# A change to a kernel

A Trainium2 kernel in Tile for eight cores. Each change is traced through the code before it is run; then its result is given, and at the end why.

## The inputs

From the reference program:

~~~python
kernel_name = 'mk_conv_preact_d2_conv_nhwc768_r4_5d087d'
~~~

The reference program's inputs, by name, type and shape, before any split over the cores:

~~~text
x: bfloat16 [16, 32, 32, 192]
L0_conv_w_qkv: bfloat16 [576, 192]
L0_conv_b_qkv: bfloat16 [576]
L0_conv_w_proj: bfloat16 [192, 192]
L0_conv_b_proj: bfloat16 [192]
L0_conv_rel_pos_h: bfloat16 [63, 16]
L0_conv_rel_pos_w: bfloat16 [63, 16]
L1_conv_registers: bfloat16 [16, 192]
L1_conv_qkv_w: bfloat16 [576, 192]
L1_conv_qkv_b: bfloat16 [576]
L1_conv_out_w: bfloat16 [192, 192]
L1_conv_out_b: bfloat16 [192]
~~~

## The kernel

This version passes the check below. Parts that the changes do not touch are left out, as marked.

~~~python
import numpy as np
import ml_dtypes
import concourse.bass as bass
from concourse import mybir
from concourse.libnrt import PhysicalAddress
from concourse.replica_groups import get_dma_mask_from_physical, logical_to_physical_core_id
BF = mybir.dt.bfloat16
F32 = mybir.dt.float32
I32 = mybir.dt.int32
ALU = mybir.AluOpType
EXP = mybir.ActivationFunctionType.Exp
AXX = mybir.AxisListType.X
SQR = mybir.ActivationFunctionType.Square
LN = mybir.ActivationFunctionType.Ln
IDN = mybir.ActivationFunctionType.Identity
NEG = -1e30
S = 1024
SCALE = 0.25
OFF = 34.0
RMAX, RMIN, BMAX = 1e25, 1e-30, 80.0
GOOD = 128
def input_shard_spec():
    return {"x": (("core_a", "core_b", "hbm"), None, None, None)}
def _wstart(i):
    return min(max(i - 3, 0), 25)
def _qrange(k0, k1):
    qs = [i for i in range(32) if _wstart(i) < k1 and _wstart(i) + 7 > k0]
    return qs[0], qs[-1] + 1
def _consts():
# ... lines 30 to 67 left out
    for hh in range(4):
        vbc[hh * 32:(hh + 1) * 32, :, 1, hh, :] = 1
    return dict(
        oh0=oh0.astype(bf), ohbd=ohbd.reshape(64, 4 * S).astype(bf), qm=qm.reshape(64, S).astype(bf),
        fc=fc, bc=bc.astype(bf), ident=np.eye(128, dtype=np.float32).astype(bf), vbc=vbc.reshape(128, 1024).astype(bf),
    )
def kernel(tc, ins, outs):
    nc = tc.nc
    out = outs[0]
    x = ins["x"]
    C = {k: nc.inline_tensor(v, name="cst_" + k) for k, v in _consts().items()}
    with (
# ... lines 80 to 82 left out
    ):
        def psc(i, n=3):
            return pp.tile([128, n, 512], F32, name=f"sc{n}{i}", tag=f"sc{n}{i}", offset=i * n * 2048)
        def pacc():
            b = l1s["banks"][l1s["a"] % len(l1s["banks"])]
            l1s["a"] += 1
            return pp.tile([128, 512], F32, name=f"acc{b}", tag=f"acc{b}", offset=b * 2048)
        def po():
            return pp.tile([128, 8, 17], F32, name="ops", tag="ops", offset=6 * 2048)
        side = {"banks": [7, 3, 4, 5], "i": 0}
        def _bank():
            b = side["banks"][side["i"] % len(side["banks"])]
            side["i"] += 1
            return b
        def pside():
            b = _bank()
            return pp.tile([128, 512], F32, name=f"side{b}", tag=f"side{b}", offset=b * 2048)
        def pside_bf():
            b = _bank()
            return pp.tile([128, 1024], BF, name=f"sidebf{b}", tag=f"sidebf{b}", offset=b * 2048)
        evs = {"pat": "V", "i": 0}
        def evac(dst, src_):
            e = evs["pat"][evs["i"] % len(evs["pat"])]
            evs["i"] += 1
            if e == "A":
                nc.scalar.activation(dst, src_, IDN)
            else:
                nc.vector.tensor_copy(dst, src_)
        def phase(banks, pat):
            side["banks"], side["i"] = banks, 0
            evs["pat"], evs["i"] = pat, 0
        nc.scalar.preload_act_table_set("natural_log_exp_and_others")
        xf = x.rearrange("b h w c -> b (h w) c")
        def load_x(i, eng, anchor=None):
            t = wp.tile([128, 8, 192], BF, name="xnat", bufs=1)
            if anchor is not None:
                late(t[0:1, 0, 0:1], anchor)
            eng.dma_start(out=t[:], in_=xf[i].rearrange("(p t) c -> p t c", t=8))
            return t
        def wnat_load(w, order, e0, e1, anchor=None):
            t = wp.tile([128, 5, 192], BF, name="wnat", bufs=1)
            if anchor is not None:
                late(t[0:1, 0, 0:1], anchor)
                late(t[64:65, 0, 0:1], anchor)
                late(t[0:1, 3, 0:1], anchor)
            a, b = (0, 192) if order == "qk" else (192, 0)
            e0.dma_start(out=t[0:64, 0:3, :], in_=w[a:a + 192, :].rearrange("(g c) i -> c g i", g=3))
            e1.dma_start(out=t[64:128, 0:3, :], in_=w[b:b + 192, :].rearrange("(g c) i -> c g i", g=3))
            e0.dma_start(out=t[0:96, 3:5, :], in_=w[384:576, :].rearrange("(g c) i -> c g i", g=2))
            return t
        def wt_bias(wt, b, order, eng):
            v = wt[96:97, 0:384].rearrange("p (g s c) -> p g s c", g=3, s=2)
            a, k = (0, 1) if order == "qk" else (1, 0)
            eng.dma_start(out=v[:, :, a, :], in_=b[0:192].rearrange("(o g c) -> o g c", o=1, g=3))
            eng.dma_start(out=v[:, :, k, :], in_=b[192:384].rearrange("(o g c) -> o g c", o=1, g=3))
            eng.dma_start(out=wt[96:97, 384:576], in_=b[384:576].rearrange("(o c) -> o c", o=1))
        def wt_make(wnat, pre, wt):
            for h in range(2):
                ps = pside_bf()
                for ch in range(5):
                    n, o = (128, ch * 128) if ch < 3 else (96, 384 + (ch - 3) * 96)
                    nc.tensor.transpose(ps[0:96, o:o + n], wnat[0:n, ch, h * 96:h * 96 + 96], ident[0:n, 0:n])
                if pre == "wt0" and h == 1:
                    nc.scalar.activation(wt[h][0:96, :], ps[0:96, 0:576], IDN)
                else:
                    evac(wt[h][0:96, :], ps[0:96, 0:576])
        x_nat0 = load_x(0, nc.sync)
        identt = cpool.tile([128, 128], BF, name="ident")
        nc.scalar.dma_start(out=identt[:], in_=C["ident"][:, :])
        ident = identt[:]
        wn0 = wnat_load(ins["L0_conv_w_qkv"], "qk", nc.scalar, nc.sync)
        fc = cpool.tile([128, 112], F32, name="fc")
        nc.sync.dma_start(out=fc[:], in_=C["fc"][:, :])
        hmask, hm16, hone, g96, hdel = fc[:, 0:4], fc[:, 4:8], fc[:, 8:12], fc[0:96, 12:108], fc[:, 108:112]
        rn = cpool.tile([63, 2, 16], BF, name="rn")
        for w, nm in enumerate("hw"):
            nc.gpsimd.dma_start(out=rn[:, w, :], in_=ins[f"L0_conv_rel_pos_{nm}"][:, :])
        wt0 = [cpool.tile([96 + h, 576], BF, name=f"wt0{h}") for h in range(2)]
        wt_bias(wt0[1], ins["L0_conv_b_qkv"], "qk", nc.gpsimd)
        bc = cpool.tile([128, 832], BF, name="bc")
        def late(t, src_):
            nc.gpsimd.tensor_copy(t, src_)
        wm = [cpool.tile([128, 128], BF, name=f"wm{g}") for g in range(3)]
        for g in range(3):
            nc.gpsimd.memset(wm[g][:], 0.0)
        nhalf = cpool.tile([96, 2], F32, name="nhalf")
        nc.gpsimd.memset(nhalf[:], -0.5)
        bd = [cpool.tile([128, 63, 4], BF, name=f"bd{w}") for w in range(2)]
        for w in range(2):
            nc.gpsimd.memset(bd[w][:], 0.0)
        def gn_stats(xT, pool_pow, sums=None):
            st = wp.tile([96, 2, 2, 6], F32, name="st")
            mv = wp.tile([96, 3, 2], F32, name="mv")
            if sums is not None:
                nc.vector.memset(mv[:, 2, 1:2], 0.0)
                nc.vector.tensor_single_scalar(mv[:, 0:2, 1], sums[:], 1.0 / S, op=ALU.mult)
            for h in range(2 if sums is None else 1):
                for n in range(2):
                    nc.vector.bn_stats(out=st[:, h, n, :], in_=xT[h][:, n * 512:(n + 1) * 512])
                nc.vector.bn_aggr(out=mv[:, 0:2, h], in_=st[:, h].rearrange("p a b -> p (a b)"))
            nh = 2 if sums is None else 1
            nc.vector.tensor_mul(mv[:, 2, 0:nh], mv[:, 0, 0:nh], mv[:, 0, 0:nh])
            ps = pside()
            nc.tensor.matmul(ps[0:96, 0:6], lhsT=g96, rhs=mv[:].rearrange("p a b -> p (a b)"), start=True, stop=True)
            gp = ps[0:96, 0:6].rearrange("p (a b) -> p a b", a=3)
            mean = wp.tile([96, 2], F32, name="mean")
            nc.vector.tensor_copy(mean[:], gp[:, 0, :])
            var = wp.tile([96, 2], F32, name="var")
# ... lines 191 to 193 left out
            rs = wp.tile([96, 2], F32, name="rs")
            if pool_pow:
                nc.gpsimd.tensor_tensor(rs[:], var[:], nhalf[:], ALU.pow)
            else:
                with tc.high_priority():
                    nc.scalar.activation(rs[:], var[:], LN)
                    nc.scalar.activation(rs[:], rs[:], EXP, scale=-0.5)
            return rs, mean
        def group_norm(xT, perm, pool_pow=True, sums=None):
            xn = [wp.tile([96 + h, S], BF, name=f"xn{h}", tag=f"xn{h}", bufs=2) for h in range(2)]
            nc.gpsimd.memset(xn[1][96:97, :], 1.0)
            rs, mean = gn_stats(xT, pool_pow, sums)
            for n in range(4 if perm else 2):
                for h in range(2):
                    w = 256 if perm else 512
                    dst, src_ = xn[h][0:96, n * w:(n + 1) * w], xT[h][0:96, n * w:(n + 1) * w]
                    if perm:
                        dst = dst.rearrange("p (c a b) -> p c a b", c=8, a=8)
                        src_ = src_.rearrange("p (a c b) -> p c a b", a=8, c=8)
                    nc.vector.tensor_scalar(out=dst, in0=src_, scalar1=mean[:, h:h + 1],
                                            scalar2=rs[:, h:h + 1], op0=ALU.subtract, op1=ALU.mult)
            return xn
        def big(nm, shape):
            return wp.tile(shape, BF, name=nm, tag="big", bufs=10)
        def big_pair(anchor):
            K4 = big("K4", [128, 4, S])
            if anchor is not None:
                late(K4[0:1, 0, 0:1], anchor)
            nc.sync.dma_start(out=K4[0:64], in_=C["oh0"][:, :].unsqueeze(1).to_broadcast([64, 4, S]))
            Q4 = big("Q4", [128, 4, S])
            return Q4, K4
        def to_xT(i, x_nat):
            xT = [cpool.tile([96, S], BF, name=f"xT{i}{h}") for h in range(2)]
            for h in range(2):
                ps = pside_bf()
                for t in range(8):
                    nc.tensor.transpose(ps[0:96, t * 128:(t + 1) * 128], x_nat[:, t, h * 96:h * 96 + 96], ident)
                evac(xT[h][:].rearrange("p (q t) -> p t q", t=8), ps[0:96, :].rearrange("p (t q) -> p t q", t=8))
            return xT
        def l0_rel(src, Q4, h0):
            rel = []
            for w in range(2):
                rt = wp.tile([128, S], BF, name=f"rt{w}", bufs=1)
                for n in range(2):
                    ps = pside()
                    for a in range(16):
                        q = n * 16 + a
                        rhs = src[:, q * 32:(q + 1) * 32] if w == 0 else src[:, q::32]
                        nc.tensor.matmul(ps[:, a * 32:(a + 1) * 32], lhsT=bd[w][:, 31 - q:63 - q, :].rearrange("p j h -> p (j h)"),
                                         rhs=rhs, start=True, stop=True)
                    if w == 0:
                        evac(rt[:, n * 512:(n + 1) * 512], ps[:])
                    else:
                        evac(rt[:].rearrange("p (a b) -> p a b", b=32)[:, :, n * 16:n * 16 + 16],
                             ps[:].rearrange("p (b a) -> p a b", b=16))
                rel.append(rt)
            for hh in range(h0, 4):
                for w in range(2):
                    nc.sync.dma_start(out=Q4[w * 32:(w + 1) * 32, hh, :], in_=rel[w][hh::4, :])
        def l0_group(g, xn, Q4, K4, first):
            stg = wp.tile([128, S], BF, name="stg", bufs=2)
            q2 = wp.tile([128, S], BF, name="q2", bufs=1)
            for n in range(2):
                ps = pside()
                for h in range(2):
                    nc.tensor.matmul(ps[:], lhsT=wt0[h][:, g * 128:(g + 1) * 128],
                                     rhs=xn[h][:, n * 512:(n + 1) * 512], start=h == 0, stop=h == 1)
                nc.vector.tensor_copy(stg[:, n * 512:(n + 1) * 512], ps[:])
                if first:
                    nc.scalar.activation(q2[:, n * 512:(n + 1) * 512], ps[:], SQR)
                if first:
                    if n == 0:
                        kmx2 = wp.tile([128, 2], F32, name="kmx2", bufs=1)
                    nc.vector.tensor_reduce(out=kmx2[64:128, n:n + 1], in_=stg[64:128, n * 512:(n + 1) * 512],
                                            axis=mybir.AxisListType.X, op=ALU.max, apply_absolute_value=True)
            kmx = wp.tile([128, 1], F32, name="kmx")
            if first:
                nc.vector.tensor_tensor(out=kmx[0:64, :], in0=kmx2[64:128, 0:1], in1=kmx2[64:128, 1:2], op=ALU.max)
            else:
                nc.vector.tensor_reduce(out=kmx[64:128, :], in_=stg[64:128, :], axis=mybir.AxisListType.X,
                                        op=ALU.max, apply_absolute_value=True)
            if first:
                nc.vector.tensor_scalar(out=wm[g][0:64, 0:128:32], in0=hm16[0:64, :], scalar1=kmx[0:64, :], scalar2=kmx[0:64, :],
                                        op0=ALU.mult, op1=ALU.mult)
                mi = wp.tile([97, S], I32, name="mif", bufs=1)
            else:
                nc.vector.tensor_mul(kmx[0:64, :], kmx[64:128, :], kmx[64:128, :])
                nc.vector.tensor_scalar(out=wm[g][0:64, 0:4], in0=hm16[0:64, :], scalar1=kmx[0:64, :], scalar2=None, op0=ALU.mult)
                nc.vector.tensor_tensor(out=q2[:], in0=stg[:], in1=stg[:], op=ALU.mult)
                mrow = wp.tile([4, S], BF, name="mrow", bufs=1)
            rows = 97 if first else 4
# ... lines 285 to 287 left out
            for n in range(2):
                ps = pside()
                nc.tensor.matmul(ps[:], lhsT=wm[g][:], rhs=q2[:, n * 512:(n + 1) * 512], start=True, stop=True)
                if first:
                    m = mi[:, n * 512:(n + 1) * 512]
                else:
                    mit = wp.tile([4, 512], I32, name="mi", bufs=1)
# ... lines 295 to 301 left out
            if first:
# ... lines 303 to 306 left out
                for hh in range(4):
                    R = 96 if hh < 2 else 64
                    nc.vector.tensor_scalar(out=K4[64:128, hh, :], in0=stg[64:128, :], scalar1=hmask[64:128, hh:hh + 1],
                                            scalar2=hone[64:128, hh:hh + 1], op0=ALU.mult, op1=ALU.add)
                    for c0, c1 in ((0, 512), (512, S)) if hh == 0 else ((0, S),):
                        nc.vector.tensor_scalar(out=Q4[R:R + 1, hh, c0:c1], in0=mi[32 * hh:32 * hh + 1, c0:c1].bitcast(F32), scalar1=-1.0,
                                                scalar2=OFF, op0=ALU.mult, op1=ALU.add)
            else:
                nc.gpsimd.tensor_copy(Q4[64:128], stg[0:64, :].unsqueeze(1).to_broadcast([64, 4, S]))
                nc.sync.dma_start(out=Q4[96:97, 0:2, :], in_=mrow[0:2, :])
                nc.sync.dma_start(out=Q4[64:65, 2:4, :], in_=mrow[2:4, :])
                for hh in range(4):
                    nc.vector.tensor_scalar(out=K4[64:128, hh, :], in0=stg[64:128, :], scalar1=hmask[64:128, hh:hh + 1],
                                            scalar2=hone[64:128, hh:hh + 1], op0=ALU.mult, op1=ALU.add)
            if first:
                for w in range(2):
                    for n in range(2):
                        ps = pside()
                        for a in range(16):
                            q = n * 16 + a
                            rhs = stg[:, q * 32:(q + 1) * 32] if w == 0 else stg[:, q::32]
                            nc.tensor.matmul(ps[0:32, a * 32:(a + 1) * 32], lhsT=bd[w][:, 31 - q:63 - q, 0], rhs=rhs, start=True, stop=True)
                        dq = Q4[w * 32:(w + 1) * 32, 0, :]
                        if w == 0:
                            evac(dq[:, n * 512:(n + 1) * 512], ps[0:32, :])
                        else:
                            evac(dq.rearrange("p (a b) -> p a b", b=32)[:, :, n * 16:n * 16 + 16],
                                 ps[0:32, :].rearrange("p (b a) -> p a b", b=16))
            l0_rel(stg, Q4, 1 if first else 0)
            return stg
        def l0_v(i, xn):
            va = cpool.tile([128, 8, 12, 17], BF, name=f"va{i}")
            nc.gpsimd.memset(va[:, :, :, 16:17], 1.0)
            for t in range(0, 8, 2):
                ps = pside()
                for u in range(2):
                    for h in range(2):
                        nc.tensor.matmul(ps[:, u * 192:(u + 1) * 192], lhsT=xn[h][:, (t + u) * 128:(t + u + 1) * 128],
                                         rhs=wt0[h][:, 384:576], start=h == 0, stop=h == 1)
                evac(va[:, t:t + 2, :, 0:16], ps[:, 0:384].rearrange("p (t h c) -> p t h c", t=2, h=12))
            return va
        l0s = {"pend": [], "units": [], "o": None, "c": 0}
        def l0_pv():
            chunk, P = l0s["pend"].pop(0)
            for j, (h, t, n, Q4, K4, va, osb, recs) in enumerate(chunk):
                if t == 0 and n == 0:
                    l0s["o"] = po()
                o = l0s["o"]
                for b in range(4):
                    qt = n * 4 + b
                    nc.tensor.matmul(o[:, qt, :], lhsT=P[:, j, b * 128:(b + 1) * 128], rhs=va[:, t, h, :],
                                     start=t == 0 and qt == 0, stop=t == 7 and qt == 7, skip_group_check=True)
                if t == 7 and n == 1:
                    nc.vector.reciprocal(recs[:, h, :], o[:, :, 16])
                    nc.vector.tensor_tensor(
                        out=osb[:, :, h * 16:(h + 1) * 16], in0=o[:, :, 0:16],
                        in1=recs[:, h, :].unsqueeze(2).to_broadcast([128, 8, 16]), op=ALU.mult)
        def l0_chunk(n, nb=3):
            chunk = l0s["units"][:n]
            del l0s["units"][:n]
            ps = psc(l0s["c"] % 2, nb)
            l0s["c"] += 1
            for j, (h, t, nn, Q4, K4, va, osb, recs) in enumerate(chunk):
                nc.tensor.matmul(ps[:, j, :], lhsT=K4[:, h % 4, t * 128:(t + 1) * 128],
                                 rhs=Q4[:, h % 4, nn * 512:(nn + 1) * 512], start=True, stop=True)
            P = wp.tile([128, 3, 512], BF, name="P", bufs=4)
            nc.scalar.activation(P[:, 0:n], ps[:, 0:n], EXP)
            l0s["pend"].append((chunk, P))
            if len(l0s["pend"]) > 2:
                l0_pv()
        def l0_attn(g, Q4, K4, va, osb, recs, run=True):
            l0s["units"] += [(g * 4 + hh, t, n, Q4, K4, va, osb, recs) for hh in range(4) for t in range(8) for n in range(2)]
            while run and len(l0s["units"]) >= 3:
                l0_chunk(3)
        def l0_out_half(h, osb, oT):
            if h == 0:
                oT += [wp.tile([96 + u, S], BF, name=f"oT{u}", bufs=1) for u in range(2)]
                nc.gpsimd.memset(oT[1][96:97, :], 1.0)
            ps = pside_bf()
            for t in range(8):
                nc.tensor.transpose(ps[0:96, t * 128:(t + 1) * 128], osb[:, t, h * 96:h * 96 + 96], ident)
            for n in range(2):
                evac(oT[h][0:96, n * 512:(n + 1) * 512], ps[0:96, n * 512:(n + 1) * 512])
        def l0_proj(oT, xT, wp0, eng):
            x1T = [wp.tile([96, S], BF, name=f"x1T{h}", bufs=2) for h in range(2)]
            for co in range(2):
                for n in range(2):
                    ps = pside()
                    sl = slice(n * 512, (n + 1) * 512)
                    if eng == "A":
                        nc.tensor.matmul(ps[0:96, :], lhsT=ident[0:96, 0:96], rhs=xT[co][:, sl], start=True, stop=False)
                    for h in range(2):
                        nc.tensor.matmul(ps[0:96, :], lhsT=wp0[h][:, co * 96:(co + 1) * 96],
                                         rhs=oT[h][:, sl], start=h == 0 and eng != "A", stop=h == 1)
                    if eng == "A":
                        nc.scalar.activation(x1T[co][:, sl], ps[0:96, :], IDN)
                    else:
                        nc.vector.tensor_add(x1T[co][:, sl], ps[0:96, :], xT[co][:, sl])
            return x1T
        def l1_alloc(anchor):
            QL, KB, VB = [], [], []
            for g in range(3):
                q = wp.tile([128, S], BF, name=f"ql{g}", bufs=2)
                late(q[0:1, 0:1], anchor)
                nc.sync.dma_start(out=q[0:64, :], in_=C["qm"][:, :])
                kb = big("kb", [128, 4, S])
                late(kb[0:1, 0, 0:1], anchor)
                nc.sync.dma_start(out=kb[0:64], in_=C["ohbd"][:, :].rearrange("p (r k) -> p r k", r=4))
                vb = big("vb", [128, 4, 8, 128])
                late(vb[0:1, 0, 0, 0:1], anchor)
                nc.sync.dma_start(out=vb[:].rearrange("p r c k -> p r (c k)"), in_=C["vbc"][:, :].unsqueeze(1).to_broadcast([128, 4, S]))
                QL.append(q)
                KB.append(kb)
                VB.append(vb)
            return QL, KB, VB
        def l1_prep(i, x1T, k1, T):
            QL, KB, VB = T
            sts = []
            xn = group_norm(x1T, True)
            vn = wp.tile([128, 8, 192], BF, name="vn", bufs=1)
            for g in range(3):
                st = wp.tile([128, S], BF, name="st1", bufs=3)
                sts.append(st)
                for n in range(2):
                    ps = pside()
                    for h in range(2):
                        nc.tensor.matmul(ps[:], lhsT=k1["wt"][h][:, g * 128:(g + 1) * 128],
                                         rhs=xn[h][:, n * 512:(n + 1) * 512], start=h == 0, stop=h == 1)
                    evac(st[:, n * 512:(n + 1) * 512], ps[:])
                    for r in (2 * n, 2 * n + 1):
                        nc.vector.tensor_copy(
                            QL[g][64:128, r * 256:(r + 1) * 256].rearrange("p (a c b) -> p c a b", a=8, c=8),
                            st[64:128, r * 256:(r + 1) * 256].rearrange("p (c a b) -> p c a b", c=8, a=8))
                    nc.vector.tensor_tensor(
                        out=KB[g][64:128, 2 * n:2 * n + 2, :].rearrange("p r (c h k) -> p (r c) h k", c=8, h=4),
                        in0=st[0:64, n * 512:(n + 1) * 512].rearrange("p (c k) -> p c k", k=32).unsqueeze(2).to_broadcast([64, 16, 4, 32]),
                        in1=bc[0:64, 128:256].rearrange("p (o h k) -> p o h k", o=1, h=4).to_broadcast([64, 16, 4, 32]), op=ALU.mult)
                if g == 0:
                    for t in range(0, 8, 2):
                        ps = pside()
                        for u in range(2):
                            for h in range(2):
                                nc.tensor.matmul(ps[:, u * 192:(u + 1) * 192], lhsT=xn[h][:, (t + u) * 128:(t + u + 1) * 128],
                                                 rhs=k1["wt"][h][:, 384:576], start=h == 0, stop=h == 1)
                        evac(vn[:, t:t + 2, :], ps[:, 0:384].rearrange("p (t c) -> p t c", t=2))
                for hh in range(4):
                    for cq in range(4):
                        eng = nc.vector if cq < 2 else nc.gpsimd
                        eng.tensor_copy(
                            VB[g][hh * 32:(hh + 1) * 32].rearrange("p r (j q) k -> p (r j) q k", q=4)[:, :, cq, hh * 16:(hh + 1) * 16],
                            vn[cq * 32:(cq + 1) * 32, :, g * 64 + hh * 16:g * 64 + (hh + 1) * 16])
                yield
            k1["st", i] = sts
        def l1_check(i, sts, kreg):
            mx = wp.tile([128, 3], F32, name="mx1", bufs=1)
            for g in range(3):
                nc.vector.tensor_reduce(out=mx[:, g:g + 1], in_=sts[g][:], axis=AXX, op=ALU.max, apply_absolute_value=True)
            pr = wp.tile([64, 2, 3], F32, name="pr1", bufs=1)
            nc.vector.tensor_copy(pr[:, 0, :], mx[64:128, :])
            nc.vector.tensor_tensor(out=pr[:, 1, :], in0=mx[0:64, :], in1=kreg[:], op=ALU.max)
            nc.vector.tensor_tensor(out=pr[:, 1, :], in0=pr[:, 1, :], in1=pr[:, 0, :], op=ALU.mult)
            ps = pside()
            nc.tensor.matmul(ps[0:4, 0:3], lhsT=hmask[0:64, :], rhs=pr[:, 1, :], start=True, stop=True)
            nc.vector.tensor_single_scalar(okl[:, i * 3:i * 3 + 3], ps[0:4, 0:3], BMAX, op=ALU.is_le)
        okt = cpool.tile([128, 8], F32, name="okt")
        nc.gpsimd.memset(okt[:], 1.0)
        okr, okl = okt[:, 0:2], okt[0:4, 2:8]
        okall = cpool.tile([128, 8, 8], F32, name="okall")
        def l0_check(i):
            mm = wp.tile([128, 2], F32, name="mm", bufs=1)
            rv = recs[i][:].rearrange("p a b -> p (a b)")
            nc.vector.tensor_reduce(out=mm[:, 0:1], in_=rv, axis=AXX, op=ALU.max)
            nc.vector.tensor_reduce(out=mm[:, 1:2], in_=rv, axis=AXX, op=ALU.min)
            nc.vector.tensor_single_scalar(mm[:, 0:1], mm[:, 0:1], RMAX, op=ALU.is_le)
            nc.vector.scalar_tensor_tensor(out=okr[:, i:i + 1], in0=mm[:, 1:2], scalar=RMIN, in1=mm[:, 0:1],
                                           op0=ALU.is_ge, op1=ALU.mult)
        def good_count():
            lo = cpool.tile([128, 1], F32, name="lo")
            nc.vector.tensor_reduce(out=lo[:], in_=okall[:].rearrange("p a b -> p (a b)"), axis=AXX, op=ALU.min)
            one = cpool.tile([128, 1], F32, name="one")
            nc.gpsimd.memset(one[:], 1.0)
            ps = pside()
            nc.tensor.matmul(ps[0:1, 0:1], lhsT=one[:], rhs=lo[:], start=True, stop=True)
            cnt = cpool.tile([1, 1], I32, name="cnt")
            nc.vector.tensor_copy(cnt[:], ps[0:1, 0:1])
            return cnt
        fs = nc.dram_tensor("fs", [2, 2, 128, 768], BF)
        def slow_heads(g, qt, kt, va, osb, rk, vr):
            for hh in range(4):
                h = g * 4 + hh
                with tc.For_i(0, 8) as qb:
                    lhs = wp.tile([128, 128], BF, name="slhs", bufs=1)
# ... lines 499 to 502 left out
                    mx = wp.tile([128, 2], F32, name="smx", bufs=1)
# ... lines 504 to 510 left out
                    P = wp.tile([128, S], BF, name="sP", tag="stg", bufs=2)
                    nc.scalar.activation(P[:], ps[:].rearrange("p a b -> p (a b)"), EXP, bias=mx[:, 0:1])
                    if rk is not None:
                        Pr = wp.tile([128, 16], BF, name="sPr", bufs=1)
# ... lines 515 to 518 left out
                    PT = wp.tile([128, S], BF, name="sPT", tag="q2", bufs=1)
                    nc.vector.tensor_copy(PT[:], pt[:])
                    if rk is not None:
                        pt = pside_bf()
                        nc.tensor.transpose(pt[0:16, 0:128], Pr[:], ident)
                        PTr = wp.tile([16, 128], BF, name="sPTr", bufs=1)
# ... lines 525 to 531 left out
                    rec = wp.tile([128, 1], F32, name="srec", bufs=1)
                    nc.vector.reciprocal(rec[:], o[:, 16:17])
                    nc.vector.tensor_scalar(out=osb[:, bass.ds(qb, 1), h * 16:(h + 1) * 16].rearrange("p o c -> p (o c)"),
                                            in0=o[:, 0:16], scalar1=rec[:], scalar2=None, op0=ALU.mult)
        def slow_v(xn, wt, va):
            for t in range(0, 8, 2):
                ps = pside()
                for u in range(2):
                    for h in range(2):
                        nc.tensor.matmul(ps[:, u * 192:(u + 1) * 192], lhsT=xn[h][:, (t + u) * 128:(t + u + 1) * 128],
                                         rhs=wt[h][:, 384:576], start=h == 0, stop=h == 1)
                nc.vector.tensor_copy(va[:, t:t + 2, :, 0:16], ps[:, 0:384].rearrange("p (t h c) -> p t h c", t=2, h=12))
            return va
        def slow_qk(g, xn, wt):
            st = wp.tile([128, S], BF, name="sst", tag="stg", bufs=2)
            for n in range(2):
                ps = pside()
                for h in range(2):
                    nc.tensor.matmul(ps[:], lhsT=wt[h][:, g * 128:(g + 1) * 128],
                                     rhs=xn[h][:, n * 512:(n + 1) * 512], start=h == 0, stop=h == 1)
                nc.vector.tensor_copy(st[:, n * 512:(n + 1) * 512], ps[:])
            return st
        def slow_image(i, k1, wp0, va0, osb0, K4, Q4):
            xs = wp.tile([128, 8, 192], BF, name="xnat", bufs=1)
            nc.sync.dma_start(out=xs[:], in_=xf[bass.ds(i, 1)].rearrange("o (p t) c -> (o p) t c", t=8))
            xT = []
            for h in range(2):
                t_ = wp.tile([96, S], BF, name="sxT", tag="st1", bufs=3)
# ... lines 560 to 585 left out
            vr = wp.tile([16, 12, 17], BF, name="svr", bufs=1)
            nc.gpsimd.memset(vr[:, :, 16:17], 1.0)
            nc.vector.tensor_copy(vr[:, :, 0:16], ps[0:16, 0:192].rearrange("p (h c) -> p h c", h=12))
            for g in range(3):
# ... lines 590 to 594 left out
                q1 = wp.tile([128, S], BF, name="sq1", tag="rt0", bufs=1)
# ... lines 596 to 598 left out
            oA = wp.tile([128, S], BF, name="soA", tag="rt1", bufs=1)
            oB = wp.tile([128, S], BF, name="soB", tag="q2", bufs=1)
# ... lines 601 to 606 left out
            for half in range(2):
                fo = final_out(half, oA[:, half * 512:(half + 1) * 512], oB[0:65, half * 512:(half + 1) * 512], x1T, k1, "slow")[0]
                nc.sync.dma_start(out=fs[bass.ds(i, 1), half].rearrange("o p c -> (o p) c"), in_=fo[:])
        def slow_path(bad, k1, wp0, va0, osb0):
            K4, Q4 = big("sK4", [128, 4, S]), big("sQ4", [128, 4, S])
            with tc.If(bad):
                with tc.For_i(0, 2) as i:
                    slow_image(i, k1, wp0, va0, osb0, K4, Q4)
                with tc.collective(replica_groups=[list(range(8))], shared_outs=[e[:, :, :] for e in every2], sems=5) as cc:
                    cc.wait_entry_barrier(synchronizes=[e[:, :, :] for e in every2])
                    send_to_0(cc, [(k, fs[i, half][:, c0:c0 + n]) for k, (i, half, c0, n) in enumerate(slots)], every2)
        l1s = {"a": 0, "banks": [7], "nb": 3, "lag": 1}
        pend1 = []
        def l1_flush(k1):
            pieces, P = pend1.pop(0)
            for kind, u, acc, a in pieces:
# ... lines 623 to 626 left out
                else:
# ... lines 628 to 632 left out
                    if last:
                        m = u["modes"][g]
                        dst = u["oA"][g * 64:(g + 1) * 64] if g < 2 else u["oB"][0:64]
                        if m:
                            rc = wp.tile([64, 512], F32, name="rc", bufs=2)
                            nc.vector.reciprocal(rc[:, 0:m], acc[64:128, 0:m])
                        if m < 512:
                            rca = wp.tile([64, 512], F32, name="rca", tag="rc", bufs=2)
# ... lines 641 to 648 left out
        def l1_drain(k1):
            while pend1:
                l1_flush(k1)
        def l1_attn(half, T, k1, modes, done):
            QL, KB, VB = T
            oA = wp.tile([128, 512], BF, name="oA", bufs=2)
            oB = wp.tile([65, 512], BF, name="oB", bufs=2)
            nc.gpsimd.memset(oB[64:65, :], 1.0)
            for g in range(3):
# ... lines 658 to 688 left out
                for b0 in range(0, len(banks), nb):
# ... lines 690 to 692 left out
                    P = wp.tile([128, 3, 512], BF, name="P1", tag="P", bufs=4)
# ... lines 694 to 722 left out
        slots = [(0, 0, 0, 768), (0, 1, 0, 768), (1, 0, 0, 768), (1, 1, 0, 384), (1, 1, 384, 384)]
        every = [nc.dram_tensor(f"every{k}", [8, 128, sl[3]], BF) for k, sl in enumerate(slots)]
        every2 = [nc.dram_tensor(f"slow{k}", [8, 128, sl[3]], BF) for k, sl in enumerate(slots)]
        def out_rows(k, r0, r1):
            i, half, c0, n = slots[k]
            o = ov[i][r0:r1, half * 512:(half + 1) * 512, :]
            if n == 768:
                return o.rearrange("r s c -> r (s c)")
            return o.rearrange("r (p t) c -> r p (t c)", t=4)[:, :, c0:c0 + n]
        def send_to_0(cc, items, every, stores=None):
            stores = [k for k, _ in items] if stores is None else stores
            engs = [mybir.EngineType.Pool, mybir.EngineType.SP]
# ... lines 735 to 739 left out
                def store(k):
                    total = sum(
                        bin(get_dma_mask_from_physical(logical_to_physical_core_id(arm.logical + j, arm.node_id_4), dst)).count("1")
                        for j in range(1, 8))
                    cc.wait_inc(cc.sems[k], total, acquire=[every[k][1:8, :, :]])
                    src_ = every[k][1:8, :, :]
                    if slots[k][3] == 768:
                        src_ = src_.rearrange("r p c -> r (p c)")
                    nc.sync.dma_start(out=out_rows(k, 1, 8), in_=src_)
# ... lines 749 to 765 left out
        def final_out(half, oA, oB, x1T, k1, mode=""):
            if mode == "slow":
                fo = [wp.tile([128, 768], BF, name="sfo", tag="mif", bufs=1)]
            elif mode == "last":
                fo = [wp.tile([128, 384], BF, name="foa", tag="fo", bufs=4), wp.tile([128, 384], BF, name="fob", tag="wnat", bufs=1)]
            else:
                fo = [wp.tile([128, 768], BF, name="fo", bufs=4)]
# ... lines 773 to 791 left out
        xT0 = [cpool.tile([96, S], BF, name=f"xT0{h}") for h in range(2)]
        sums = cpool.tile([96, 2], F32, name="sums")
        for h in range(2):
# ... lines 795 to 800 left out
            else:
                nc.scalar.activation(dst, src_, IDN, accum_out=sums[:, 0:1])
                sq = wp.tile([96, S], BF, name="sqs", tag="q2", bufs=1)
                nc.scalar.activation(sq[:], xT0[h][:], SQR, accum_out=sums[:, 1:2])
        wt_make(wn0, "wt0", wt0)
        xnA = group_norm(xT0, False, False, sums)
        rrep = cpool.tile([63, 2, 4, 16], BF, name="rrep")
        nc.gpsimd.tensor_copy(rrep[:], rn[:].unsqueeze(2).to_broadcast([63, 2, 4, 16]))
        ps = pside_bf()
# ... lines 810 to 815 left out
        osb = [cpool.tile([128, 8, 192], BF, name=f"osb{i}") for i in range(2)]
        recs = [cpool.tile([128, 12, 8], F32, name=f"recs{i}") for i in range(2)]
        QK = big_pair(None)
        evs["pat"] = "A"
        stg = l0_group(0, xnA, *QK, True)
        phase([6, 7], "A")
        va0 = l0_v(0, xnA)
        phase([7], "V")
        anchor = stg[0:1, 0:1]
        late(bc[0:1, 0:1], anchor)
        nc.sync.dma_start(out=bc[:], in_=C["bc"][:, :])
        l0_attn(0, *QK, va0, osb[0], recs[0])
        for g in (1, 2):
            QK = big_pair(anchor)
            stg = l0_group(g, xnA, *QK, False)
            anchor = stg[0:1, 0:1]
            l0_attn(g, *QK, va0, osb[0], recs[0])
        x_nat1 = load_x(1, nc.sync, anchor)
        xT1 = to_xT(1, x_nat1)
        xnB = group_norm(xT1, False)
        for g in range(3):
            QK = big_pair(anchor)
            stg = l0_group(g, xnB, *QK, False)
            anchor = stg[0:1, 0:1]
            if g == 0:
                va1 = l0_v(1, xnB)
            l0_attn(g, *QK, va1, osb[1], recs[1], g < 2)
            if g == 0:
                anchorL1 = (anchor, stg[96:97, 0:1])
        anchor, anchor1 = anchorL1
        pn = cpool.tile([96, 2, 192], BF, name="pn")
        late(pn[0:1, 0, 0:1], anchor)
        nc.gpsimd.dma_start(out=pn[:], in_=ins["L0_conv_w_proj"].rearrange("(a p) c -> p a c", p=96))
        wp0 = [cpool.tile([96 + h, 192], BF, name=f"wp0{h}") for h in range(2)]
        for h in range(2):
# ... lines 851 to 853 left out
            evac(wp0[h][0:96, :], ps[0:96, 0:192])
        late(wp0[1][96:97, 0:1], anchor1)
        nc.gpsimd.dma_start(out=wp0[1][96:97, :], in_=ins["L0_conv_b_proj"].rearrange("(o c) -> o c", o=1))
        k1 = {}
        wn1 = wnat_load(ins["L1_conv_qkv_w"], "kq", nc.gpsimd, nc.gpsimd, anchor)
        k1["wt"] = [cpool.tile([96 + h, 576], BF, name=f"wt1{h}") for h in range(2)]
        wt_make(wn1, "wt1", k1["wt"])
        for c0 in (0, 64, 384):
            late(k1["wt"][1][96:97, c0:c0 + 1], anchor1)
        wt_bias(k1["wt"][1], ins["L1_conv_qkv_b"], "kq", nc.gpsimd)
        rvm = bc[:, 256:448]
        on = cpool.tile([96, 2, 192], BF, name="on")
        late(on[0:1, 0, 0:1], anchor)
        nc.gpsimd.dma_start(out=on[:], in_=ins["L1_conv_out_w"].rearrange("(a p) c -> p a c", p=96))
        k1["woA"] = cpool.tile([128, 192], BF, name="woA")
        k1["woB"] = cpool.tile([65, 192], BF, name="woB")
        ps = pside_bf()
# ... lines 871 to 877 left out
        rgn = cpool.tile([16, 192], BF, name="rgn")
# ... lines 879 to 881 left out
        for h in range(2):
            ps = pside_bf()
            nc.tensor.transpose(ps[0:96, 0:16], rgn[:, h * 96:(h + 1) * 96], ident[0:16, 0:16])
            t = cpool.tile([96 + h, 128], BF, name=f"rgT{h}")
# ... lines 886 to 888 left out
            nc.vector.tensor_copy(t[0:96, 0:64].rearrange("p (a b) -> p a b", a=4), ps[0:96, 0:16].unsqueeze(1).to_broadcast([96, 4, 16]))
            rgT.append(t)
        k1["RK"], k1["VR"] = [], []
        kreg = cpool.tile([64, 3], F32, name="kreg")
        for g in range(3):
# ... lines 894 to 896 left out
            rk = cpool.tile([128, 128], BF, name=f"RK{g}")
            nc.vector.memset(rk[:], 0.0)
            for hh in range(4):
                nc.vector.tensor_scalar(out=rk[64:128, hh * 16:(hh + 1) * 16], in0=ps[0:64, 0:16], scalar1=hmask[0:64, hh:hh + 1],
                                        scalar2=None, op0=ALU.mult)
            nc.vector.tensor_reduce(out=kreg[:, g:g + 1], in_=ps[0:64, 0:16], axis=AXX, op=ALU.max, apply_absolute_value=True)
            k1["RK"].append(rk)
        ps = pside()
        for h in range(2):
            nc.tensor.matmul(ps[:, 0:192], lhsT=rgT[h][:], rhs=k1["wt"][h][:, 384:576], start=h == 0, stop=h == 1)
        for g in range(3):
            vr = cpool.tile([128, 2, 64], BF, name=f"VR{g}")
            nc.vector.tensor_tensor(out=vr[:, 0, :], in0=ps[:, g * 64:(g + 1) * 64], in1=rvm[:, g * 64:(g + 1) * 64], op=ALU.mult)
            nc.vector.tensor_copy(vr[:, 1, :], rvm[:, 0:64])
            k1["VR"].append(vr)
        TA = l1_alloc(anchorL1[0])
        oT = []
        l0_out_half(0, osb[0], oT)
        l0_out_half(1, osb[0], oT)
        x1Ta = l0_proj(oT, xT0, wp0, "V")
        for _ in l1_prep(0, x1Ta, k1, TA):
            pass
        l1_check(0, k1["st", 0], kreg)
        fos = {}
        def done_fn(i, half, x1T, then=None):
            def f(oA, oB):
                fos[i * 2 + half] = final_out(half, oA, oB, x1T, k1, "last" if i * 2 + half == 3 else "")
                if then is not None:
                    then()
            return f
        oTb = []
        l0_out_half(0, osb[1], oTb)
        gen = l1_attn(0, TA, k1, (512, 512, 512), done_fn(0, 0, x1Ta))
        n = 0
        while l0s["units"]:
            l0_chunk(min(3, len(l0s["units"])))
            n += 1
            if n % 3 == 0:
                next(gen, None)
        while l0s["pend"]:
            l0_pv()
        phase([6, 7, 5, 4], "A")
        l0_out_half(1, osb[1], oTb)
        x1Tb = l0_proj(oTb, xT1, wp0, "A")
        for _ in gen:
# ... lines 942 to 945 left out
        TB = l1_alloc(anchorL1[0])
        prep = l1_prep(1, x1Tb, k1, TB)
        next(prep)
        with tc.collective(replica_groups=[list(range(8))], shared_outs=[e[:, :, :] for e in every] + [okall[:]], sems=6) as cc:
            def send(k, *stores):
                return lambda: send_to_0(cc, [(k, fos[k][0][:])] if k < 3 else [(3, fos[3][0][:]), (4, fos[3][1][:])], every, stores)
            for n, _ in enumerate(l1_attn(1, TA, k1, (0, 0, 0), done_fn(0, 1, x1Ta, send(1, 0, 1)))):
                if n == 3:
                    send(0)()
# ... lines 955 to 972 left out
~~~

## The check

Each version is built for the chip and then run in the instruction-level simulator with its race detector on. The run must end, and the outputs must be finite and agree with the reference within bounds. A version can fail by a data race, a semaphore race, a deadlock, NaN or inf, wrong values, a read of memory that it has not written, or a refusal by the build. The simulator fills memory that was never written with NaN and refuses most reads of bytes that still belong to an earlier tile. Tile gives a tile its slot at its first write; tiles of one tag take their slots in the order in which the code first writes them, while other ready work may be reordered; a deadlock over slots is found when the kernel is built.

## Change 1, to the kernel above

~~~diff
--- before.py
+++ after.py
@@ -95,9 +95,11 @@
             side["i"] += 1
             return b
         def pside():
+            split()
             b = _bank()
             return pp.tile([128, 512], F32, name=f"side{b}", tag=f"side{b}", offset=b * 2048)
         def pside_bf():
+            split()
             b = _bank()
             return pp.tile([128, 1024], BF, name=f"sidebf{b}", tag=f"sidebf{b}", offset=b * 2048)
         evs = {"pat": "V", "i": 0}
@@ -111,6 +113,26 @@
         def phase(banks, pat):
             side["banks"], side["i"] = banks, 0
             evs["pat"], evs["i"] = pat, 0
+        bgs = {"rate": 0.0, "acc": 0.0, "ctx": None, "anchor": None}
+        def bg_close():
+            if bgs["ctx"] is not None:
+                bgs["ctx"].__exit__(None, None, None)
+                bgs["ctx"] = None
+        def split():
+            if not bgs["rate"]:
+                return
+            bg_close()
+            bgs["acc"] += bgs["rate"]
+            while bgs["acc"] >= 1:
+                bgs["acc"] -= 1
+                if len(l0s["units"]) >= 3:
+                    l0_chunk(3)
+            if bgs["anchor"] is not None:
+                bgs["ctx"] = tc.issue_after(bgs["anchor"])
+                bgs["ctx"].__enter__()
+        def bg(rate):
+            bg_close()
+            bgs["rate"] = rate
         nc.scalar.preload_act_table_set("natural_log_exp_and_others")
         xf = x.rearrange("b h w c -> b (h w) c")
         def load_x(i, eng, anchor=None):
@@ -162,6 +184,13 @@
         bc = cpool.tile([128, 832], BF, name="bc")
         def late(t, src_):
             nc.gpsimd.tensor_copy(t, src_)
+        marks = []
+        def mark(stg):
+            t = cpool.tile([128, 1], BF, name=f"mark{len(marks)}")
+            marks.append(t)
+            late(t[0:1, :], stg[0:1, 0:1])
+            late(t[96:97, :], stg[96:97, 0:1])
+            return t
         wm = [cpool.tile([128, 128], BF, name=f"wm{g}") for g in range(3)]
         for g in range(3):
             nc.gpsimd.memset(wm[g][:], 0.0)
@@ -227,6 +256,8 @@
             for h in range(2):
                 ps = pside_bf()
                 for t in range(8):
+                    if t == 4:
+                        split()
                     nc.tensor.transpose(ps[0:96, t * 128:(t + 1) * 128], x_nat[:, t, h * 96:h * 96 + 96], ident)
                 evac(xT[h][:].rearrange("p (q t) -> p t q", t=8), ps[0:96, :].rearrange("p (t q) -> p t q", t=8))
             return xT
@@ -237,6 +268,8 @@
                 for n in range(2):
                     ps = pside()
                     for a in range(16):
+                        if a == 8:
+                            split()
                         q = n * 16 + a
                         rhs = src[:, q * 32:(q + 1) * 32] if w == 0 else src[:, q::32]
                         nc.tensor.matmul(ps[:, a * 32:(a + 1) * 32], lhsT=bd[w][:, 31 - q:63 - q, :].rearrange("p j h -> p (j h)"),
@@ -256,6 +289,8 @@
             for n in range(2):
                 ps = pside()
                 for h in range(2):
+                    if h:
+                        split()
                     nc.tensor.matmul(ps[:], lhsT=wt0[h][:, g * 128:(g + 1) * 128],
                                      rhs=xn[h][:, n * 512:(n + 1) * 512], start=h == 0, stop=h == 1)
                 nc.vector.tensor_copy(stg[:, n * 512:(n + 1) * 512], ps[:])
@@ -340,6 +375,8 @@
             for t in range(0, 8, 2):
                 ps = pside()
                 for u in range(2):
+                    if u:
+                        split()
                     for h in range(2):
                         nc.tensor.matmul(ps[:, u * 192:(u + 1) * 192], lhsT=xn[h][:, (t + u) * 128:(t + u + 1) * 128],
                                          rhs=wt0[h][:, 384:576], start=h == 0, stop=h == 1)
@@ -367,23 +404,26 @@
             ps = psc(l0s["c"] % 2, nb)
             l0s["c"] += 1
             for j, (h, t, nn, Q4, K4, va, osb, recs) in enumerate(chunk):
-                nc.tensor.matmul(ps[:, j, :], lhsT=K4[:, h % 4, t * 128:(t + 1) * 128],
-                                 rhs=Q4[:, h % 4, nn * 512:(nn + 1) * 512], start=True, stop=True)
+                mm = nc.tensor.matmul(ps[:, j, :], lhsT=K4[:, h % 4, t * 128:(t + 1) * 128],
+                                      rhs=Q4[:, h % 4, nn * 512:(nn + 1) * 512], start=True, stop=True)
+            bgs["anchor"] = mm.ins
             P = wp.tile([128, 3, 512], BF, name="P", bufs=4)
             nc.scalar.activation(P[:, 0:n], ps[:, 0:n], EXP)
             l0s["pend"].append((chunk, P))
             if len(l0s["pend"]) > 2:
                 l0_pv()
-        def l0_attn(g, Q4, K4, va, osb, recs, run=True):
+        def l0_queue(g, Q4, K4, va, osb, recs):
+            while len(l0s["units"]) >= 3:
+                l0_chunk(3)
             l0s["units"] += [(g * 4 + hh, t, n, Q4, K4, va, osb, recs) for hh in range(4) for t in range(8) for n in range(2)]
-            while run and len(l0s["units"]) >= 3:
-                l0_chunk(3)
         def l0_out_half(h, osb, oT):
             if h == 0:
                 oT += [wp.tile([96 + u, S], BF, name=f"oT{u}", bufs=1) for u in range(2)]
                 nc.gpsimd.memset(oT[1][96:97, :], 1.0)
             ps = pside_bf()
             for t in range(8):
+                if t == 4:
+                    split()
                 nc.tensor.transpose(ps[0:96, t * 128:(t + 1) * 128], osb[:, t, h * 96:h * 96 + 96], ident)
             for n in range(2):
                 evac(oT[h][0:96, n * 512:(n + 1) * 512], ps[0:96, n * 512:(n + 1) * 512])
@@ -396,6 +436,8 @@
                     if eng == "A":
                         nc.tensor.matmul(ps[0:96, :], lhsT=ident[0:96, 0:96], rhs=xT[co][:, sl], start=True, stop=False)
                     for h in range(2):
+                        if h:
+                            split()
                         nc.tensor.matmul(ps[0:96, :], lhsT=wp0[h][:, co * 96:(co + 1) * 96],
                                          rhs=oT[h][:, sl], start=h == 0 and eng != "A", stop=h == 1)
                     if eng == "A":
@@ -430,6 +472,8 @@
                 for n in range(2):
                     ps = pside()
                     for h in range(2):
+                        if h:
+                            split()
                         nc.tensor.matmul(ps[:], lhsT=k1["wt"][h][:, g * 128:(g + 1) * 128],
                                          rhs=xn[h][:, n * 512:(n + 1) * 512], start=h == 0, stop=h == 1)
                     evac(st[:, n * 512:(n + 1) * 512], ps[:])
@@ -445,6 +489,8 @@
                     for t in range(0, 8, 2):
                         ps = pside()
                         for u in range(2):
+                            if u:
+                                split()
                             for h in range(2):
                                 nc.tensor.matmul(ps[:, u * 192:(u + 1) * 192], lhsT=xn[h][:, (t + u) * 128:(t + u + 1) * 128],
                                                  rhs=k1["wt"][h][:, 384:576], start=h == 0, stop=h == 1)
@@ -821,27 +867,35 @@
         phase([6, 7], "A")
         va0 = l0_v(0, xnA)
         phase([7], "V")
-        anchor = stg[0:1, 0:1]
+        anchor = mark(stg)[0:1, :]
         late(bc[0:1, 0:1], anchor)
         nc.sync.dma_start(out=bc[:], in_=C["bc"][:, :])
-        l0_attn(0, *QK, va0, osb[0], recs[0])
-        for g in (1, 2):
-            QK = big_pair(anchor)
-            stg = l0_group(g, xnA, *QK, False)
-            anchor = stg[0:1, 0:1]
-            l0_attn(g, *QK, va0, osb[0], recs[0])
+        l0_queue(0, *QK, va0, osb[0], recs[0])
+        QK = big_pair(anchor)
+        bg(1.4)
+        stg = l0_group(1, xnA, *QK, False)
+        anchor = mark(stg)[0:1, :]
+        l0_queue(1, *QK, va0, osb[0], recs[0])
+        QK = big_pair(anchor)
+        bg(1.05)
+        stg = l0_group(2, xnA, *QK, False)
         x_nat1 = load_x(1, nc.sync, anchor)
         xT1 = to_xT(1, x_nat1)
         xnB = group_norm(xT1, False)
-        for g in range(3):
-            QK = big_pair(anchor)
-            stg = l0_group(g, xnB, *QK, False)
-            anchor = stg[0:1, 0:1]
-            if g == 0:
-                va1 = l0_v(1, xnB)
-            l0_attn(g, *QK, va1, osb[1], recs[1], g < 2)
-            if g == 0:
-                anchorL1 = (anchor, stg[96:97, 0:1])
+        anchor = mark(stg)[0:1, :]
+        l0_queue(2, *QK, va0, osb[0], recs[0])
+        QK = big_pair(anchor)
+        bg(0.9)
+        stg = l0_group(0, xnB, *QK, False)
+        mk = mark(stg)
+        anchor = mk[0:1, :]
+        anchorL1 = (anchor, mk[96:97, :])
+        va1 = l0_v(1, xnB)
+        l0_queue(0, *QK, va1, osb[1], recs[1])
+        QK = big_pair(anchor)
+        bg(0.8)
+        stg = l0_group(1, xnB, *QK, False)
+        anchor_g2 = mark(stg)[0:1, :]
         anchor, anchor1 = anchorL1
         pn = cpool.tile([96, 2, 192], BF, name="pn")
         late(pn[0:1, 0, 0:1], anchor)
@@ -909,14 +963,21 @@
             nc.vector.tensor_tensor(out=vr[:, 0, :], in0=ps[:, g * 64:(g + 1) * 64], in1=rvm[:, g * 64:(g + 1) * 64], op=ALU.mult)
             nc.vector.tensor_copy(vr[:, 1, :], rvm[:, 0:64])
             k1["VR"].append(vr)
-        TA = l1_alloc(anchorL1[0])
+        l0_queue(1, *QK, va1, osb[1], recs[1])
+        QK = big_pair(anchor_g2)
+        bg(0.8)
+        stg = l0_group(2, xnB, *QK, False)
+        TA = l1_alloc(anchor_g2)
         oT = []
         l0_out_half(0, osb[0], oT)
         l0_out_half(1, osb[0], oT)
         x1Ta = l0_proj(oT, xT0, wp0, "V")
+        l0_queue(2, *QK, va1, osb[1], recs[1])
+        bg(0.5)
         for _ in l1_prep(0, x1Ta, k1, TA):
             pass
         l1_check(0, k1["st", 0], kreg)
+        bg(0)
         fos = {}
         def done_fn(i, half, x1T, then=None):
             def f(oA, oB):
@@ -931,7 +992,7 @@
         while l0s["units"]:
             l0_chunk(min(3, len(l0s["units"])))
             n += 1
-            if n % 3 == 0:
+            if n % 2 == 0:
                 next(gen, None)
         while l0s["pend"]:
             l0_pv()
~~~

### Trace

1. Diff, in order.
   - `pside`/`pside_bf` call `split()` first.
   - New `bgs`, `bg_close`, `split`, `bg`: emit `l0_chunk(3)` at a rate and open `tc.issue_after(anchor)`.
   - New `mark`: [128,1] BF tiles in `cpool`, rows 0 and 96 written by Pool.
   - `split()` inside the loops of `to_xT`, `l0_rel`, `l0_group`, `l0_v`, `l0_out_half`, `l0_proj`, `l1_prep` (side bank open).
   - `l0_chunk` stores `mm.ins`; `l0_attn` becomes `l0_queue`, which drains older units, then appends.
   - The main sequence is unrolled: tag `big`, `anchor`, `anchorL1`, `load_x`.
   - The weight section now precedes image 1's group 2; TA takes `anchor_g2`.
   - `bg(0)` after `l1_check`; `n % 3` becomes `n % 2`.

2. Names and early calls. `split` reads `l0s` and `l0_chunk`, defined further down. Early `pside` calls meet `if not bgs["rate"]: return`. The first nonzero rate is `bg(1.4)`, after both exist. `l0_chunk` and `l0_pv` use `psc` and `po`, never `pside`, so no recursion. In `split` the anchor is never None once a chunk has run: acc 1.4 gives one chunk at the first call.

3. PSUM banks. Does a chunk placed inside an open accumulation disturb it? `psc` with n=3 covers banks 0-2 and 3-5, `po` bank 6, and side tiles bank 7, since `phase([7], "V")` holds from before `bg(1.4)` until `phase([6, 7, 5, 4], "A")`, after `bg(0)`. In `l0_group`: h=0 start in bank 7, chunk in banks 0-2 or 3-5, PV in bank 6, h=1 in bank 7. The Trainium skill's PSUM page says `first_mm` clears only the bank it writes, on the quadrants written. Bank 7 keeps its bits, so the sum is intact. In `l0_v` and `l1_prep` the u=0 pair is complete before the split, and in `l0_rel` every matmul is its own group. Closed.

4. `issue_after` edges. Each points from a later traced TensorE instruction to an earlier chunk matmul. `split` closes the context before emitting chunks; `l0_queue` may emit with the old one open, but that edge also points backwards. `tc.high_priority()` is entered only for `pool_pow=False`, which is `xnA` at rate 0. `bg(0)` closes the last context before `tc.collective` and before the slow path. A cycle would then need a slot wait on a later access; steps 5 to 7 test that.

5. Tag `big`, 10 slots. Order: A0 = 0,1; A1 = 2,3; A2 = 4,5; B0 = 6,7; B1 = 8,9; B2 = 10,11; TA = 12-17; TB = 18-23.
   - Tiles 10,11 need A0 released. A0's 64 units: some go in group A1, and `l0_queue(1)` drains to under 3; the rest go in the next splits. All are traced before B2's pair.
   - TA's 17 needs tile 7, of B0. `l0_queue(1, ...B1)` drains B0: 256 queued up to there leaves 256 mod 3 = 1 unit. Is that one traced after TA? `l0_group(2, xnB)` runs first at rate 0.8 with many splits, so the chunk holding it precedes `l1_alloc`.
   - TB's wants are the same indices as formerly (8-13), and B1 and B2 are fully emitted by the `while l0s["units"]` loop. The use of 12,13 by `l1_attn(1, TA, ...)` after TB's allocation is unchanged. No added cycle.

6. Other shared tags. `stg` has 2 slots: B0's stg needs A1's, whose `mark` is already traced; A2's stg is held until its mark, traced before B0's. B1's needs A2's, B2's needs B0's, both marked. `xn` has 2 slots: `l1_prep(0)` needs `xnA`, last read in group A2. `xnat` needs the image 0 transposes only. `oT`: `oTb` follows `l0_proj`.

7. Tag `P`, 4 slots, in the final loop. An L0 tile is consumed after two more L0 chunks; with `n % 2` one L1 step falls between them, so if a step allocates one P tile the distance is 3, within 4. L1 tiles are flushed after fewer L0 tiles than with 3. The body of `l1_attn` is partly left out, so the exact number per step is not decided here.

8. Data order of the units. Are `osb` slices read before their PV is traced?
   - `l0_out_half(0/1, osb[0])`: A2's units were drained by `l0_queue(0, ...B0)` except 192 mod 3 = 0, and pending chunks flushed during B0. All written.
   - `l0_out_half(0, osb[1])` reads columns 0:96, heads 0-5. `l0_queue(2, ...)` drains to 320 mod 3 = 2 units, belonging to head 7. Heads 4 and 5 ended long before. All written.
   - `l0_out_half(1, osb[1])` follows the drain of units and pend.
   - `va1` is written before `l0_queue(0, ...B0)` appends B0's units, so no chunk of B precedes it. K4/Q4 of each group are likewise queued only after `l0_group`.

9. Count at the end. After `l0_queue(2)` 66 units stand. Splits under `bg(0.5)`: group_norm 1, three groups times 4 = 12, V part 8, check 1, total 22, giving about 11 chunks. About 11 remain, so about 5 `next(gen)` calls instead of 22 // 3 = 7. The generator is finished later by `for _ in gen`, so no piece is lost. With fewer steps, acc7 may be open when `l0_proj` asks for side bank 7; the later L1 flushes need nothing from that side tile by any printed line, so a wait there ends. The omitted lines of `l1_attn` keep a residue of doubt.

10. `mark` reads. Row 0 and row 96 are written; the readers take `[0:1, :]` and `mk[96:97, :]` only. Those are [1,1] BF, as the stg slices were; starts 0 and 96, SBUF, legal for Pool copies. In the printed copies `anchor1` goes to partition 96 as previously. The Trainium skill's GPSIMD page warns that consecutive Pool instructions do not order different cores: `late(t[64:65,...], anchor)` reads row 0 written by another core, but this is a tracked tile dependency, so the semaphore is generated. Five marks add about 160 bytes per partition; the total cannot be formed from the printed pools.

11. Weighing. Nothing found leads to a failure. The riskiest new access is the chunk matmul inside an open side accumulation, closed by `phase([7], "V")` against banks 0-6. The next is TA's slot wait on B0, closed by the splits in `l0_group(2, xnB)`. What remains is the hidden L1 interleave and the small space growth. The forecast is a pass.

Verdict before the run: it passes the check (chance of passing: 77 in 100).

### Result

The version passed the check.

## Why change 1 passed

A near version deadlocked:

~~~text
concourse.bass_interp.DeadlockException: Deadlock detected!
Tile oT1_3604 (needed by I-3605, InstMemset from kernel.py::415) is waiting for a slot of tag 'oT1' (without tag= or offset=, a tile's tag is its name) of pool 'work' (bufs=1); all of that tag's slots are held by oT1_3012.
Tile oB_4624 (needed by I-4625, InstMemset from kernel.py::695) is waiting for a slot of tag 'oB' (without tag= or offset=, a tile's tag is its name) of pool 'work' (bufs=2); all of that tag's slots are held by oB_3654, oB_4231.
[cut]
~~~

From that version to this one:

~~~diff
--- before.py
+++ after.py
@@ -185,4 +185,11 @@
         def late(t, src_):
             nc.gpsimd.tensor_copy(t, src_)
+        marks = []
+        def mark(stg):
+            t = cpool.tile([128, 1], BF, name=f"mark{len(marks)}")
+            marks.append(t)
+            late(t[0:1, :], stg[0:1, 0:1])
+            late(t[96:97, :], stg[96:97, 0:1])
+            return t
         wm = [cpool.tile([128, 128], BF, name=f"wm{g}") for g in range(3)]
         for g in range(3):
@@ -861,5 +868,5 @@
         va0 = l0_v(0, xnA)
         phase([7], "V")
-        anchor = stg[0:1, 0:1]
+        anchor = mark(stg)[0:1, :]
         late(bc[0:1, 0:1], anchor)
         nc.sync.dma_start(out=bc[:], in_=C["bc"][:, :])
@@ -868,5 +875,5 @@
         bg(1.4)
         stg = l0_group(1, xnA, *QK, False)
-        anchor = stg[0:1, 0:1]
+        anchor = mark(stg)[0:1, :]
         l0_queue(1, *QK, va0, osb[0], recs[0])
         QK = big_pair(anchor)
@@ -876,11 +883,12 @@
         xT1 = to_xT(1, x_nat1)
         xnB = group_norm(xT1, False)
-        anchor = stg[0:1, 0:1]
+        anchor = mark(stg)[0:1, :]
         l0_queue(2, *QK, va0, osb[0], recs[0])
         QK = big_pair(anchor)
         bg(0.9)
         stg = l0_group(0, xnB, *QK, False)
-        anchor = stg[0:1, 0:1]
-        anchorL1 = (anchor, stg[96:97, 0:1])
+        mk = mark(stg)
+        anchor = mk[0:1, :]
+        anchorL1 = (anchor, mk[96:97, :])
         va1 = l0_v(1, xnB)
         l0_queue(0, *QK, va1, osb[1], recs[1])
@@ -888,5 +896,5 @@
         bg(0.8)
         stg = l0_group(1, xnB, *QK, False)
-        anchor_g2 = stg[0:1, 0:1]
+        anchor_g2 = mark(stg)[0:1, :]
         anchor, anchor1 = anchorL1
         pn = cpool.tile([96, 2, 192], BF, name="pn")
~~~

The tightest place is tag `stg` with `bufs=2`. `anchorL1` is read again in `TB = l1_alloc(anchorL1[0])`, so without marks image 1's group 0 `stg` keeps one slot until then. Group 2's `stg` therefore needs group 1's slot.

In the near version, `anchor_g2 = stg[0:1, 0:1]` is read by `TA = l1_alloc(anchor_g2)`, traced after `l0_group(2, xnB, *QK, False)`. Group 2's `Q4` gets its `big` slot only at its first write, the copies from that new `stg`. TA's `kb` shares tag `big` and must be first written after `Q4`. The cycle is: new `stg`, group 1's `stg` release, TA's `late`, `Q4`'s first write, new `stg`.

`anchor_g2 = mark(stg)[0:1, :]` copies the value at once, so group 1's slot is freed. In the kernel before change 1, the anchor from image 1's group 1 was last read by `big_pair(anchor)` into `K4`, which comes before `Q4`; only group 0 stayed pinned.

The printed message names `oT1` and `oB`. These are likely downstream waits, since the `stg` wait is not in the uncut part. The deciding rule, slot at first write and one order per tag, is the check's statement.

The trace in hindsight. The forecast was right. Step 6 decided it: `mark` frees the two `stg` slots. It did not notice that group 1's tile would otherwise be held by TA, and step 5 counted `big` releases without `Q4`'s first write coming from `stg`, so the reason is only half there.

Step 10 is false in "reads row 0 written by another core": Pool cores count from an operand's start partition, and the mark's row 0 and the write at 64 both start their operands, so both are core 0's.

Steps 7 and 9 rested on left-out `l1_attn` lines; the pass settles their slot and interleave doubts for the build and simulator. Space in step 10 is settled too. The chip was not run.

To carry over. When an anchor slice of a rotating tile is kept for later allocations, find its last reader and check whether that reader must follow, within another tag's first-write order, a tile filled from the next rotating tile.
